# Attention pooling, gated expert networks and domain-selected two-class softmax heads

A Trainium2 kernel in raw Bass, and a series of changes to it. Each change is traced through the code, then its result is given.

The kernel streams `x` through the four-round ring `xring`; Scalar sums each tile, Vector scores it, and a masked softmax gives the weights with which the tensor engine pools rows into `feat_ps`, eight rounds to a block of 128 rows. Finished blocks are copied to `rows`, turned into PSUM through `turned_feat`, and split into `feat_hi` and `feat_lo` by Scalar and Vector. Gpsimd loads weight units, which are mostly split into high and low parts as well, and the tensor engine's `unit` accumulates gate and expert panels in the four rotating slots of `z_ps`. Scalar reads those slots, Vector handles the gates and the heads, and `out_sb` is stored at the end. Each engine runs its own queue, and counted semaphores such as `feat_ready`, `z_read` and `prm_loaded` order one queue against another.

## The inputs

The reference program's inputs, by name, type and shape:

~~~text
r_x: float32 [512, 64, 768]
r_D: int32 [512]
L0_rec_aw: float32 [768]
L0_rec_gW1: float32 [4, 768, 384]
L0_rec_gb1: float32 [4, 384]
L0_rec_gW2: float32 [4, 384, 8]
L0_rec_gb2: float32 [4, 8]
L0_rec_eW1: float32 [8, 768, 768]
L0_rec_eb1: float32 [8, 768]
L0_rec_bn1_g: float32 [8, 768]
L0_rec_bn1_b: float32 [8, 768]
L0_rec_eW2: float32 [8, 768, 384]
L0_rec_eb2: float32 [8, 384]
L0_rec_bn2_g: float32 [8, 384]
L0_rec_bn2_b: float32 [8, 384]
L0_rec_hW: float32 [4, 384, 2]
L0_rec_hb: float32 [4, 2]
~~~

## The kernel

This version passes the check below. Parts that the changes do not touch are left out, as marked.

~~~python
from contextlib import ExitStack
import concourse.bass as bass
from concourse import mybir
F32 = mybir.dt.float32
F32R = mybir.dt.float32r
BF16 = mybir.dt.bfloat16
I32 = mybir.dt.int32
ALU = mybir.AluOpType
ACT = mybir.ActivationFunctionType
AX = mybir.AxisListType
P = 128
EPS = 1e-05
BN_SCALE = float((1.0 + EPS) ** -0.5)
CHUNK = 256
CG = 4
ROUND_TILES = 8
RING_ROUNDS = 4
BLOCK_ROUNDS = 8
RAW = 4
SPLIT = 3
AHEAD = 2
KU = 3
MT = 3
UNIT_COLS = MT * P
WIN = 30
LOW = 32
ZB = 4
IN_FLIGHT = 4
NATIVE = 3
THIRDS = 3
def rec_kernel(nc, x, D, aw, gW1, gb1, gW2, gb2, eW1, eb1, bn1_g, bn1_b, eW2, eb2, bn2_g, bn2_b, hW, hb, out):
    B, L, DM = x.shape
    H, _, HD = gW1.shape
    E = eW1.shape[0]
    KT = DM // P
    HT = HD // P
    NCH = B // CHUNK
    CB = CHUNK // P
    NBLK = B // P
    ROUNDS = NBLK * BLOCK_ROUNDS
# ... lines 41 to 45 left out
    with ExitStack() as ctx:
        def sb(name, shape, dt=F32):
            return ctx.enter_context(nc.sbuf_tensor(name, shape, dt))
        def psum(name, shape):
            return ctx.enter_context(nc.psum_tensor(name, shape, F32))
        def sem(name):
            return ctx.enter_context(nc.semaphore(name))
        PANELS = []
# ... lines 54 to 61 left out
        UNITS = [(c, kind, q, half) for c, kind, q in PANELS for half in range(2)]
        SLOTS = len(UNITS)
        PANEL_AT = {p: n for n, p in enumerate(PANELS)}
        def is_native(c, q):
            return c == 0 and q < NATIVE
        def panel_of(c, kind, q):
            return PANEL_AT[(c, kind, q)]
        def unit_of(c, kind, q, half):
            return 2 * PANEL_AT[(c, kind, q)] + half
        def is_split(u):
            c, kind, q, _ = UNITS[u]
            return kind != "c" or not is_native(c, q)
        SPLITS = []
        for u in range(SLOTS):
            SPLITS.append((SPLITS[-1] if SPLITS else 0) + is_split(u))
        SPLIT_UNITS = [u for u in range(SLOTS) if is_split(u)]
        def raw_slot(u):
            return (SPLITS[u] - 1) % RAW
        def split_slot(u):
            return (SPLITS[u] - 1) % SPLIT
        def tiles(panel, m):
            return MT * panel + m + 1
        SPLIT_EXPERTS = [(c, q) for c in range(NCH) for q in range(E) if not is_native(c, q)]
        SPLIT_EXPERT_AT = {e: n for n, e in enumerate(SPLIT_EXPERTS)}
        def h1_count(c, q, panel):
            return 2 * SPLIT_EXPERT_AT[(c, q)] + panel + 1
        def before_expert(c, q):
            if q:
                return c, q - 1
            return (c - 1, E - 1) if c else None
        def h1_slot(c, q, panel):
            at = unit_of(c, "ab"[panel], q, 1) + 2
            if panel == 0 and q and not is_native(c, q - 1):
                at = max(at, unit_of(c, "c", q - 1, 0) + 2)
            return min(at, unit_of(c, "c", q, panel) - 1)
# ... lines 97 to 100 left out
        ADD_SLOT = {unit_of(c, "c", q, 1) + 2: (c, q) for c in range(NCH) for q in range(E) if (c, q) != (NCH - 1, E - 1)}
        PICK_SLOT = {unit_of(c, "c", q, 0): (c, q) for c in range(NCH) for q in range(E)}
        def gate_at(c):
            return unit_of(c, "g", 0, 0)
        GATE_LOGITS, GATE_COPY, GATE_PICK, GATE_NORM, GATE_SET = (
            {gate_at(c) + n: c for c in range(NCH)} for n in (2 * H, 2 * H + 1, 2 * H + 2, 2 * H + 3, 2 * H + 4))
        HEAD_SLOT = gate_at(1) + 2 * H + 4
        FIRST_ROUNDS = CB * BLOCK_ROUNDS
        SLOT_THIRD = THIRDS * FIRST_ROUNDS + 1
        def to_score(third):
            return range(3 * third, min(3 * third + 3, ROUND_TILES))
        BLOCK_SLOT = {THIRDS * (BLOCK_ROUNDS * (b + 1) + 1) - SLOT_THIRD: b for b in range(CB, NBLK)}
# ... lines 113 to 134 left out
        with nc.sbuf_tensor("w2raw", [P, 2, KU, UNIT_COLS], F32) as w2raw:
# ... lines 136 to 238 left out
        def x_count(r):
            return 16 * (r // RING_ROUNDS + 1)
        def wait_unit_used(eng, u):
            if u % 2 == 0:
                eng.wait_ge(half_used, u // 2 + 1)
            else:
                eng.wait_ge(z_ready, tiles(u // 2, MT - 1))
        def wait_loaded(eng, u):
            _, _, q, half = UNITS[u]
            if is_split(u):
                eng.wait_ge(w_loaded[raw_slot(u)], 16 * ((SPLITS[u] - 1) // RAW + 1))
            else:
                eng.wait_ge(w2_loaded[half], 16 * (q + 1))
        N1, N2 = E * KT, E * HT
        GW2_AT = 2 * P
        HW_AT = GW2_AT + H * HT * E
        D_AT = HW_AT + H * HT * 2
        PRM_LOADS = 12
        def hidden(head, m):
            return (h1, hid_b)[head // 2][:, HT * (head % 2) + m, :]
        def turned_feat(b, g):
            return (z_ps if b < CB else feat_ps)[:, g, 0:KU * P]
        block = ctx.enter_context(nc.Block())
        @block.sync
        def _(sp):
            def load_round(r):
                if r == FIRST_ROUNDS:
                    for u in range(AHEAD):
                        sp.wait_ge(w_loaded[u], 16)
                if r >= RING_ROUNDS:
                    sp.wait_ge(feat_added, r + 1 - RING_ROUNDS)
                for j in range(CG):
                    rr, jj = divmod(r * CG + j - IN_FLIGHT, CG)
                    if rr >= 0:
                        sp.wait_ge(x_loaded[rr % RING_ROUNDS][jj], x_count(rr))
                    b, rb = divmod(r, BLOCK_ROUNDS)
                    sp.dma_start(xring[:, r % RING_ROUNDS, j, :, :],
                                 x_v[b, rb, :, j, :, :]).then_inc(x_loaded[r % RING_ROUNDS][j], 16)
            for r in range(RING_ROUNDS):
                load_round(r)
            sp.wait_ge(zeroed, 1)
            for a, at, src in ((0, 0, eb1), (0, N1, bn1_g), (0, 2 * N1, eb2), (1, 0, bn1_b), (1, N1, bn2_g),
                               (1, N1 + N2, bn2_b), (1, N1 + 2 * N2, gb1)):
                src = src.rearrange("e (m p) -> (e m) p", p=P)
                sp.dma_start(prm_rows[at:at + src.shape[0], a, :], src).then_inc(prm_loaded, 16)
            sp.dma_start(D_i.bitcast(I32), D.rearrange("(b p) -> b p", p=P)).then_inc(prm_loaded, 16)
            sp.dma_start(gW2_rows, gW2.rearrange("h (m p) e -> (h m) (p e)", p=P)).then_inc(prm_loaded, 16)
            sp.dma_start(hW_rows, hW.rearrange("h (m p) c -> (h m) (p c)", p=P)).then_inc(prm_loaded, 16)
            sp.dma_start(gb2_bc[:, :, :], gb2.partition_broadcast(P)).then_inc(prm_loaded, 16)
            sp.dma_start(hb_bc[:, :, :], hb.partition_broadcast(P)).then_inc(prm_loaded, 16)
            for r in range(RING_ROUNDS, ROUNDS):
                load_round(r)
            sp.wait_ge(out_ready, NCH)
            sp.dma_start(out.rearrange("(b p) c -> p b c", p=P), out_sb[:, :, :]).then_inc(stored, 16)
            sp.wait_ge(stored, 16)
        @block.gpsimd
        def _(pool):
            nc.gpsimd.memset(ident[:, :], 0.0).then_inc(ident_zero, 1)
            pool.wait_ge(ident_zero, 1)
            nc.gpsimd.affine_select(out=ident[:, :], in_=ident[:, :], compare_op=ALU.not_equal, fill=1.0,
                                    base=0, pattern=[[-1, P]], channel_multiplier=1).then_inc(ident_ready, 1)
            for u in range(SLOTS):
                c, kind, q, half = UNITS[u]
                if u in (0, 2):
                    r = FIRST_ROUNDS - 1
                    pool.wait_ge(x_loaded[r % RING_ROUNDS][CG - 2 if u == 0 else CG - 1], x_count(r))
                ks = slice(KU * half, KU * half + KU)
                if kind == "g":
                    src = gW1_v[q, :, ks, :]
                elif kind == "c":
                    src = eW2_v[q, :, ks, :]
                else:
                    cols = UNIT_COLS * (kind == "b")
                    src = eW1_v[q, :, ks, cols:cols + UNIT_COLS]
                if is_split(u):
                    if SPLITS[u] > RAW:
                        pool.wait_ge(lo_ready, SPLITS[u] - RAW)
                    pool.dma_start(wraw[:, raw_slot(u), :, :], src).then_inc(w_loaded[raw_slot(u)], 16)
                else:
                    if q == 0:
                        pool.wait_ge(logits_ready, 1)
                    else:
                        wait_unit_used(pool, unit_of(c, "c", q - 1, half))
                    pool.dma_start(w2raw[:, half, :, :], src).then_inc(w2_loaded[half], 16)
        @block.scalar
        def _(act):
            act.dma_start(aw_bc[:, :], aw.partition_broadcast(P)).then_inc(aw_loaded, 16)
            def split_hi(u):
                if u >= SLOTS or not is_split(u):
                    return
                wait_loaded(act, u)
                if SPLITS[u] > SPLIT:
                    wait_unit_used(act, SPLIT_UNITS[SPLITS[u] - 1 - SPLIT])
                nc.scalar.activation(whi[:, split_slot(u), :, :], wraw[:, raw_slot(u), :, :],
                                     ACT.Copy).then_inc(hi_ready, 1)
            def sum_rows(r, ts):
                for t in ts:
                    j, i = divmod(t, 2)
                    if i == 0:
                        act.wait_ge(x_loaded[r % RING_ROUNDS][j], x_count(r))
                    at = r * ROUND_TILES + t
                    if at >= 2:
                        act.wait_ge(summed, at - 1)
                    if t == 0 and r >= 2:
                        act.wait_ge(mask_ready, r - 1)
                    nc.scalar.activation(copy_out[:, t % 2, :], xring[:, r % RING_ROUNDS, j, i, :], ACT.Copy,
                                         accum_out=rowsum[:, r % 2, t:t + 1]).then_inc(summed, 1)
            def softmax_exp(r):
                act.wait_ge(max_ready, r + 1)
                for h in range(2):
                    last = nc.scalar.activation(prob[0:ROUND_TILES, h, :], soft_ps[0:ROUND_TILES, L * h:L * h + L], ACT.Exp,
                                                bias=neg_max[:, r % 2, h:h + 1], accum_out=expsum[:, h:h + 1])
                last.then_inc(exp_ready, 1)
            def place_probs(r):
                act.wait_ge(prob_turned, r + 1)
                if r:
                    act.wait_ge(feat_added, r)
                for h in range(2):
                    p = slice(L * h, L * h + L)
                    last = nc.scalar.activation(pwin[p, :, WIN + h], soft_ps[p, P:P + ROUND_TILES], ACT.Copy)
                last.then_inc(pwin_ready, 1)
            def copy_rows(b):
                act.wait_ge(feat_added, (b + 1) * BLOCK_ROUNDS)
                nc.scalar.activation(rows[:, 0:DM // 2], feat_ps[:, 0, 0:DM // 2], ACT.Copy).then_inc(rows_a, 1)
            def features_hi(b, g):
                act.wait_ge(feat_turned, 2 * b + g + 1)
                c, j = divmod(b, CB)
                nc.scalar.activation(feat_hi[:, c, KU * g:KU * g + KU, P * j:P * j + P],
                                     turned_feat(b, g).rearrange("p (k n) -> p k n", k=KU),
                                     ACT.Copy).then_inc(feat_hi_ready, 1)
            def read_tile(panel, m, dest, col, scaled):
                act.wait_ge(z_ready, tiles(panel, m))
                src = z_ps[:, (MT * panel + m) % ZB, 0:CHUNK]
                if scaled:
                    ins = nc.scalar.activation(dest, src, ACT.Relu, bias=bias[:, col:col + 1], scale=scale[:, col:col + 1])
                else:
                    ins = nc.scalar.activation(dest, src, ACT.Relu, bias=bias[:, col:col + 1])
                ins.then_inc(z_read, 1)
# ... lines 377 to 389 left out
            def read_h2(c, q, ms):
                if ms[0] == 0:
                    if q:
                        act.wait_ge(rep_added, E * c + q)
                    elif c:
                        act.wait_ge(rep_added, E * c)
                    else:
                        act.wait_ge(params_ready, 1)
                for m in ms:
                    read_tile(panel_of(c, "c", q), m, h2[:, m, :], N1 + HT * q + m, True)
            def read_gate(c, head, ms):
                if ms[0] == 0 and head % 2 == 0:
                    if not c:
                        act.wait_ge(params_ready, 1)
                    elif head == 0:
                        act.wait_ge(h1_ready, h1_count(c - 1, E - 1, 1))
                    else:
                        wait_unit_used(act, unit_of(c - 1, "c", E - 1, 1))
                for m in ms:
                    read_tile(panel_of(c, "g", head), m, hidden(head, m), N1 + N2 + HT * head + m, False)
            def read_panel(u, ms):
                c, kind, q, half = UNITS[u]
                if half == 0:
                    return
                if kind == "g":
                    read_gate(c, q, ms)
                elif kind == "c":
                    read_h2(c, q, ms)
                else:
                    read_h1(c, q, "ab".index(kind), ms)
            def gate_exp(c):
                act.wait_ge(gmax_ready, c + 1)
                for b in range(CB):
                    last = nc.scalar.activation(gexp[:, b, :], gl[:, b, :], ACT.Exp, bias=gmax[:, b:b + 1],
                                                accum_out=gsum[:, b:b + 1])
                last.then_inc(gexp_ready, 1)
            def head_exp(c):
                act.wait_ge(omax_ready, c + 1)
                for b in range(CB):
                    last = nc.scalar.activation(oexp[:, b, :], ol[:, b, :], ACT.Exp, bias=omax[:, b:b + 1],
                                                accum_out=osum[:, b:b + 1])
                last.then_inc(oexp_ready, 1)
            for r in range(FIRST_ROUNDS):
                sum_rows(r, range(0, 4))
                if r:
                    softmax_exp(r - 1)
                sum_rows(r, range(4, 5))
                if r == BLOCK_ROUNDS + 1:
                    copy_rows(0)
                sum_rows(r, range(5, 7))
                if r:
                    place_probs(r - 1)
                sum_rows(r, range(7, ROUND_TILES))
                if r == BLOCK_ROUNDS + 1:
                    for g in range(2):
                        features_hi(0, g)
            softmax_exp(FIRST_ROUNDS - 1)
            split_hi(0)
            place_probs(FIRST_ROUNDS - 1)
            split_hi(1)
            sum_rows(FIRST_ROUNDS, to_score(0))
            copy_rows(1)
            for g in range(2):
                features_hi(1, g)
            for s in range(SLOTS):
                r, third = divmod(SLOT_THIRD + s, THIRDS)
                if s - 1 in BLOCK_SLOT:
                    copy_rows(BLOCK_SLOT[s - 1])
                if r <= ROUNDS:
                    split_hi(s + AHEAD)
                if s:
                    read_panel(s - 1, (2,))
                if r > ROUNDS:
                    split_hi(s + AHEAD)
                if s - 2 in BLOCK_SLOT:
                    for g in range(2):
                        features_hi(BLOCK_SLOT[s - 2], g)
                if s in GATE_NORM:
                    gate_exp(GATE_NORM[s])
                ts = to_score(third) if r < ROUNDS else ()
                sum_rows(r, ts[:1])
                if third == 0 and FIRST_ROUNDS <= r - 2 < ROUNDS:
                    place_probs(r - 2)
                sum_rows(r, ts[1:2])
                if third == 1 and FIRST_ROUNDS < r <= ROUNDS:
                    softmax_exp(r - 1)
                sum_rows(r, ts[2:])
                read_panel(s, (0, 1))
                if s == HEAD_SLOT + 1:
                    head_exp(0)
            read_panel(SLOTS - 1, (2,))
            head_exp(1)
        @block.vector
        def _(dve):
            links = [0]
            def link(ins):
                links[0] += 1
                ins.then_inc(link_dve, 1)
                dve.wait_ge(link_dve, links[0])
            nc.vector.memset(h2[:, :, :], 0.0).then_inc(zeroed, 1)
            nc.vector.memset(pwin[:, :, :], 0.0)
            nc.vector.memset(prob[:, :, :], 0.0)
# ... lines 492 to 496 left out
            def split_lo(u):
                if u >= SLOTS or not is_split(u):
                    return
                dve.wait_ge(hi_ready, SPLITS[u])
                nc.vector.tensor_tensor(wlo[:, split_slot(u), :, :], wraw[:, raw_slot(u), :, :],
                                        whi[:, split_slot(u), :, :].bitcast(F32), ALU.subtract).then_inc(lo_ready, 1)
            def score_tiles(r, ts):
                for t in ts:
                    j, i = divmod(t, 2)
                    if i == 0:
                        dve.wait_ge(x_loaded[r % RING_ROUNDS][j], x_count(r))
                    at = r * ROUND_TILES + t
                    if at >= 2:
                        dve.wait_ge(scored, at - 1)
                    nc.vector.tensor_tensor_reduce(
                        out=prod_out[:, t % 2, :], in0=xring[:, r % RING_ROUNDS, j, i, :], in1=aw_bc[:, :], scale=1.0,
                        scalar=0.0, op0=ALU.mult, op1=ALU.add, accum_out=score[:, r % 2, t:t + 1]).then_inc(scored, 1)
            def mask_scores(r):
                dve.wait_ge(summed, (r + 1) * ROUND_TILES)
                nc.vector.tensor_scalar(penalty[:, :], rowsum[:, r % 2, :], 0.0, -3e38, ALU.is_equal,
                                        ALU.mult).then_inc(pen_ready, 1)
                dve.wait_ge(pen_ready, r + 1)
                dve.wait_ge(scored, (r + 1) * ROUND_TILES)
                nc.vector.scalar_tensor_tensor(out=masked[:, r % 2, :], in0=penalty[:, :], scalar=3.0,
                                               in1=score[:, r % 2, :], op0=ALU.mult, op1=ALU.add).then_inc(mask_ready, 1)
            def softmax_max(r):
                dve.wait_ge(scores_turned, r + 1)
                nc.vector.tensor_reduce(neg_max[:, r % 2, :],
                                        soft_ps[0:ROUND_TILES, 0:P].rearrange("t (h l) -> t h l", h=2),
                                        AX.X, ALU.max, negate=True).then_inc(max_ready, 1)
            def softmax_norm(r):
                dve.wait_ge(exp_ready, r + 1)
                nc.vector.reciprocal(recip[:, :], expsum[:, :]).then_inc(recip_ready, 1)
                dve.wait_ge(recip_ready, r + 1)
                nc.vector.tensor_tensor(prob[0:ROUND_TILES, :, :], prob[0:ROUND_TILES, :, :],
                                        recip[:, :].unsqueeze(2).to_broadcast([ROUND_TILES, 2, L]),
                                        ALU.mult).then_inc(prob_ready, 1)
            def copy_rows(b):
                dve.wait_ge(feat_added, (b + 1) * BLOCK_ROUNDS)
                nc.vector.tensor_copy(rows[:, DM // 2:DM], feat_ps[:, 1, 0:DM // 2]).then_inc(rows_b, 1)
            def features_lo(b, g):
                dve.wait_ge(feat_hi_ready, 2 * b + g + 1)
                c, j = divmod(b, CB)
                ks = slice(KU * g, KU * g + KU)
                nc.vector.tensor_tensor(feat_lo[:, c, ks, P * j:P * j + P],
                                        turned_feat(b, g).rearrange("p (k n) -> p k n", k=KU),
                                        feat_hi[:, c, ks, P * j:P * j + P].bitcast(F32),
                                        ALU.subtract).then_inc(feat_ready, 1)
            def split_h1(c, q, half):
                n = SPLIT_EXPERT_AT[(c, q)]
# ... lines 547 to 561 left out
            def pick_gate(c, q):
                n = E * c + q
                if n:
                    dve.wait_ge(gate_bc_ready, n)
                nc.vector.tensor_copy(pick[:, :], sel[:, q:q + 1].to_broadcast([P, P])).then_inc(pick_ready, 1)
# ... lines 567 to 579 left out
            def add_last():
                c, q = NCH - 1, E - 1
                dve.wait_ge(gate_bc_ready, E * NCH)
                for m in range(HT):
                    dve.wait_ge(z_read, tiles(panel_of(c, "c", q), m))
                    nc.vector.tensor_tensor(h2[:, m, :], h2[:, m, :], gate_bc, ALU.mult).then_inc(last_gated, 1)
                    dve.wait_ge(last_gated, m + 1)
                    if m == 0:
                        dve.wait_ge(rep_added, E * NCH - 1)
                    nc.vector.tensor_tensor(rep[:, m, :], rep[:, m, :], h2[:, m, :], ALU.add).then_inc(last_added, 1)
            def head_pick(c):
                dve.wait_ge(out_logits, c + 1)
                for b in range(CB):
                    last = nc.vector.tensor_tensor(osel[:, b, :, :], out_ps[b].rearrange("p (h c) -> p h c", c=2),
                                                   hb_bc[:, :, :], ALU.add)
                link(last)
                link(nc.vector.tensor_tensor(osel[:, :, :, :], osel[:, :, :, :],
                                             head_is[:, CB * c:CB * c + CB, :].unsqueeze(3).to_broadcast([P, CB, H, 2]),
                                             ALU.mult))
                link(nc.vector.tensor_reduce(ol[:, :, :], osel[:, :, :, :].rearrange("p b h c -> p b c h"), AX.X, ALU.add))
                nc.vector.tensor_reduce(omax[:, :], ol[:, :, :], AX.X, ALU.max, negate=True).then_inc(omax_ready, 1)
            def head_norm(c):
                dve.wait_ge(oexp_ready, c + 1)
                link(nc.vector.reciprocal(orec[:, :], osum[:, :]))
                nc.vector.tensor_tensor(out_sb[:, CB * c:CB * c + CB, :], oexp[:, :, :],
                                        orec[:, :].unsqueeze(2).to_broadcast([P, CB, 2]),
                                        ALU.mult).then_inc(out_ready, 1)
            def gate_copy(c):
                dve.wait_ge(logits_ready, c + 1)
                for h in range(H):
                    rows_h = slice(32 * h, 32 * h + E)
                    last = nc.vector.tensor_copy(glogit[rows_h, :], logit_ps[rows_h, :])
                last.then_inc(gl_ready, 1)
            def gate_pick(c):
                dve.wait_ge(gl_turned, c + 1)
                for b in range(CB):
                    turned_b = turn_ps[:, P * b:P * b + P].rearrange("p (h e) -> p h e", h=H)
                    link(nc.vector.tensor_tensor(gsel[:, b, :, :], turned_b[:, :, 0:E], gb2_bc[:, :, :], ALU.add))
                    link(nc.vector.tensor_tensor(gsel[:, b, :, :], gsel[:, b, :, :],
                                                 head_is[:, CB * c + b, :].unsqueeze(2).to_broadcast([P, H, E]),
                                                 ALU.mult))
                    link(nc.vector.tensor_reduce(gl[:, b, :], gsel[:, b, :, :].rearrange("p h e -> p e h"),
                                                 AX.X, ALU.add))
                nc.vector.tensor_reduce(gmax[:, :], gl[:, :, :], AX.X, ALU.max, negate=True).then_inc(gmax_ready, 1)
            def gate_norm(c):
                dve.wait_ge(gexp_ready, c + 1)
                link(nc.vector.reciprocal(grec[:, :], gsum[:, :]))
                nc.vector.tensor_tensor(gate[:, :, :], gexp[:, :, :],
                                        grec[:, :].unsqueeze(2).to_broadcast([P, CB, E]),
                                        ALU.mult).then_inc(gate_ready, 1)
            def gate_set(c):
                dve.wait_ge(gate_turned, c + 1)
                if c:
                    dve.wait_ge(gate_bc_ready, E * c)
                nc.vector.tensor_copy(gateT[0:E, :], turn_ps[0:E, 0:CHUNK]).then_inc(gateT_hi_ready, 1)
                dve.wait_ge(gateT_hi_ready, c + 1)
                nc.vector.tensor_tensor(gateT[LOW:LOW + E, :], turn_ps[0:E, 0:CHUNK], gateT[0:E, :].bitcast(F32),
                                        ALU.subtract).then_inc(gateT_ready, 1)
            def set_params():
                dve.wait_ge(prm_turned, 1)
                nc.vector.tensor_copy(gW2_sb[:, :, :],
                                      turn_ps[:, GW2_AT:HW_AT].rearrange("p (e r) -> p r e", e=E))
                nc.vector.tensor_copy(hW_sb[:, :, :], turn_ps[:, HW_AT:D_AT].rearrange("p (c r) -> p r c", c=2))
                for h in range(H):
                    nc.vector.tensor_scalar(head_is[:, :, h], turn_ps[:, D_AT:D_AT + NBLK], float(h), None,
                                            ALU.is_equal)
                nc.vector.tensor_copy(prm[:, 0, 0:2 * N1 + N2], turn_ps[:, 0:2 * N1 + N2])
                nc.vector.tensor_copy(prm[:, 1, 0:N1 + 2 * N2 + H * HT],
                                      turn_ps[:, P:P + N1 + 2 * N2 + H * HT]).then_inc(prm_read, 1)
                dve.wait_ge(prm_read, 1)
                nc.vector.tensor_scalar(scale[:, 0:N1], prm[:, 0, N1:2 * N1], BN_SCALE, None, ALU.mult)
                link(nc.vector.tensor_scalar(scale[:, N1:N1 + N2], prm[:, 1, N1:N1 + N2], BN_SCALE, None, ALU.mult))
                nc.vector.tensor_tensor(bias[:, 0:N1], prm[:, 0, 0:N1], scale[:, 0:N1], ALU.mult)
                link(nc.vector.tensor_tensor(bias[:, N1:N1 + N2], prm[:, 0, 2 * N1:2 * N1 + N2], scale[:, N1:N1 + N2],
                                             ALU.mult))
                nc.vector.tensor_tensor(bias[:, 0:N1], bias[:, 0:N1], prm[:, 1, 0:N1], ALU.add)
                nc.vector.tensor_tensor(bias[:, N1:N1 + N2], bias[:, N1:N1 + N2],
                                        prm[:, 1, N1 + N2:N1 + 2 * N2], ALU.add)
                nc.vector.tensor_copy(bias[:, N1 + N2:N1 + N2 + H * HT],
                                      prm[:, 1, N1 + 2 * N2:N1 + 2 * N2 + H * HT]).then_inc(params_ready, 1)
            dve.wait_ge(aw_loaded, 16)
            for r in range(FIRST_ROUNDS):
                score_tiles(r, range(0, 1))
                if r:
                    mask_scores(r - 1)
                score_tiles(r, range(1, 3))
                if r:
                    softmax_max(r - 1)
                if r == BLOCK_ROUNDS + 2:
                    for g in range(2):
                        features_lo(0, g)
                score_tiles(r, range(3, 5))
                if r:
                    softmax_norm(r - 1)
                if r == BLOCK_ROUNDS + 1:
                    copy_rows(0)
                score_tiles(r, range(5, ROUND_TILES))
                if r == BLOCK_ROUNDS + 2:
                    dve.wait_ge(prm_loaded, 16 * PRM_LOADS)
                    nc.vector.tensor_copy(D_f, D_i.bitcast(I32)).then_inc(D_ready, 1)
            mask_scores(FIRST_ROUNDS - 1)
            set_params()
            softmax_max(FIRST_ROUNDS - 1)
            softmax_norm(FIRST_ROUNDS - 1)
            split_lo(0)
            split_lo(1)
            score_tiles(FIRST_ROUNDS, to_score(0))
            copy_rows(1)
            for g in range(2):
                features_lo(1, g)
            for s in range(SLOTS):
                r, third = divmod(SLOT_THIRD + s, THIRDS)
                if s in GATE_COPY:
                    gate_copy(GATE_COPY[s])
                if s in GATE_PICK:
                    gate_pick(GATE_PICK[s])
                if s - 1 in BLOCK_SLOT:
                    copy_rows(BLOCK_SLOT[s - 1])
                ts = to_score(third) if r < ROUNDS else ()
                score_tiles(r, ts[:1])
                if third == 0 and r <= ROUNDS:
                    mask_scores(r - 1)
                if third == 1 and FIRST_ROUNDS < r <= ROUNDS:
                    softmax_max(r - 1)
                if third == 2 and FIRST_ROUNDS < r <= ROUNDS:
                    softmax_norm(r - 1)
                split_lo(s + AHEAD)
                for c, q, half in H1_SLOT.get(s, ()):
                    split_h1(c, q, half)
                score_tiles(r, ts[1:])
                if s - 2 in BLOCK_SLOT:
                    for g in range(2):
# ... lines 712 to 729 left out
        def _(pe):
            def products(psum_tile, w_hi, w_lo, a_hi, a_lo, first, last):
                nc.tensor.matmul(psum_tile, w_hi, a_hi, start=first, stop=False)
                nc.tensor.matmul(psum_tile, w_hi, a_lo, start=False, stop=False)
                return nc.tensor.matmul(psum_tile, w_lo, a_hi, start=False, stop=last)
            def unit(u):
                c, kind, q, half = UNITS[u]
                panel = u // 2
                if is_split(u):
                    pe.wait_ge(lo_ready, SPLITS[u])
                    if kind == "c":
                        pe.wait_ge(h1_ready, h1_count(c, q, half))
                        a_hi, a_lo = h1_hi, h1_lo
                    else:
                        a_hi, a_lo = feat_hi[:, c, :, :], feat_lo[:, c, :, :]
                    slot = split_slot(u)
                else:
                    wait_loaded(pe, u)
                for m in range(MT):
                    z = z_ps[:, (MT * panel + m) % ZB, 0:CHUNK]
                    cols = slice(P * m, P * m + P)
                    if half == 0 and tiles(panel, m) > ZB:
                        pe.wait_ge(z_read, tiles(panel, m) - ZB)
                    for k in range(KU):
                        kk = KU * half + k
                        if is_split(u):
                            last = products(z, whi[:, slot, k, cols], wlo[:, slot, k, cols], a_hi[:, kk, :],
                                            a_lo[:, kk, :], kk == 0, kk == KT - 1)
                        else:
                            if m == 0:
                                pe.wait_ge(z_read, tiles(panel_of(c, "ab"[half], q), k))
                            last = nc.tensor.matmul(z, w2raw[:, half, k, cols], h1[:, kk, :], start=(kk == 0),
                                                    stop=(kk == KT - 1))
                    if half == 1:
                        last.then_inc(z_ready, 1)
                if half == 0:
                    last.then_inc(half_used, 1)
            def turn_scores(r):
                pe.wait_ge(mask_ready, r + 1)
                nc.tensor.transpose(soft_ps[0:ROUND_TILES, 0:P], masked[:, r % 2, :], ident[:, :]).then_inc(scores_turned, 1)
            def turn_probs(r):
                pe.wait_ge(prob_ready, r + 1)
                nc.tensor.transpose(soft_ps[:, P:2 * P], prob[:, :, :].rearrange("t h l -> t (h l)"),
                                    ident[:, :]).then_inc(prob_turned, 1)
            def add_features(r, between=None):
                pe.wait_ge(pwin_ready, r + 1)
                b, in_block = divmod(r, BLOCK_ROUNDS)
                if b and in_block == 0:
                    pe.wait_ge(rows_a, b)
                    pe.wait_ge(rows_b, b)
                    if b > CB:
                        pe.wait_ge(feat_ready, 2 * b)
                for i in range(2):
                    if i and between is not None:
                        turn_scores(between)
                    at = WIN - (4 * in_block + 2 * i)
                    for half in range(2):
                        for j in range(CG):
                            last = nc.tensor.matmul(feat_ps[32 * j:32 * j + 32, half, 0:DM // 2],
                                                    pwin[:, 2 * j + i, at:at + 32],
                                                    xring[:, r % RING_ROUNDS, j, i, DM // 2 * half:DM // 2 * (half + 1)],
                                                    start=(in_block == 0 and i == 0),
                                                    stop=(in_block == BLOCK_ROUNDS - 1 and i == 1),
                                                    tile_position=(0, 32 * j))
                last.then_inc(feat_added, 1)
            def turn_features(b):
                pe.wait_ge(rows_a, b + 1)
                pe.wait_ge(rows_b, b + 1)
                for g in range(2):
                    for k in range(KU):
                        last = nc.tensor.transpose(turned_feat(b, g)[:, P * k:P * k + P], rows[:, KU * g + k:DM:KT],
                                                   ident[:, :])
                    last.then_inc(feat_turned, 1)
            def gate_broadcast(c, q):
                n = E * c + q
                pe.wait_ge(pick_ready, n + 1)
                pe.wait_ge(gateT_ready, c + 1)
                if n:
                    pe.wait_ge(gated_ready, n)
                nc.tensor.matmul(gate_bc, pick[:, :], gateT[:, :], start=True, stop=True).then_inc(gate_bc_ready, 1)
            def gate_logits(c):
                pe.wait_ge(z_read, tiles(panel_of(c, "g", H - 1), MT - 1))
                if c:
                    pe.wait_ge(gated_ready, E * c)
                for m in range(HT):
                    for head in range(H):
                        last = nc.tensor.matmul(logit_ps[32 * head:32 * head + E, :], gW2_sb[:, HT * head + m, :],
                                                hidden(head, m), start=(m == 0), stop=(m == HT - 1),
                                                tile_position=(0, 32 * head))
                last.then_inc(logits_ready, 1)
            def head_logits(c):
                pe.wait_ge(feat_ready, 2 * NBLK)
                if c == 0:
                    pe.wait_ge(rep_added, E)
                for m in range(HT):
                    if c:
                        pe.wait_ge(last_added, m + 1)
                    for b in range(CB):
                        last = nc.tensor.matmul(out_ps[b], rep[:, m, P * b:P * b + P], hW_m[:, m, :, :],
                                                start=(m == 0), stop=(m == HT - 1))
                last.then_inc(out_logits, 1)
            def turn_gate_logits(c):
                pe.wait_ge(gl_ready, c + 1)
                for b in range(CB):
                    last = nc.tensor.transpose(turn_ps[:, P * b:P * b + P], glogit[:, P * b:P * b + P], ident[:, :])
                last.then_inc(gl_turned, 1)
            def turn_gate(c):
                pe.wait_ge(gate_ready, c + 1)
                for b in range(CB):
                    last = nc.tensor.transpose(turn_ps[0:E, P * b:P * b + P], gate[:, b, :], ident[:, :])
                last.then_inc(gate_turned, 1)
            def turn_params():
                pe.wait_ge(prm_loaded, 16 * PRM_LOADS)
                pe.wait_ge(D_ready, 1)
                for a, n in ((0, 2 * N1 + N2), (1, N1 + 2 * N2 + H * HT)):
                    nc.tensor.transpose(turn_ps[:, P * a:P * a + n], prm_rows[0:n, a, :], ident[0:n, 0:n])
                n = H * HT
                for src, cols, at in ((gW2_rows, E, GW2_AT), (hW_rows, 2, HW_AT)):
                    for e in range(cols):
                        nc.tensor.transpose(turn_ps[:, at + n * e:at + n * e + n], src[:, e::cols], ident[0:n, 0:n])
                last = nc.tensor.transpose(turn_ps[:, D_AT:D_AT + NBLK], D_f, ident[0:NBLK, 0:NBLK])
                last.then_inc(prm_turned, 1)
            pe.wait_ge(ident_ready, 1)
            turn_scores(0)
            for r in range(FIRST_ROUNDS):
                turn_probs(r)
                if r == BLOCK_ROUNDS:
                    turn_features(0)
                add_features(r, r + 1 if r + 1 < FIRST_ROUNDS else None)
                if r == BLOCK_ROUNDS + 2:
                    turn_params()
            turn_features(1)
            for s in range(SLOTS):
                r, third = divmod(SLOT_THIRD + s, THIRDS)
                if s in (gate_at(c) for c in range(NCH)):
                    pe.wait_ge(feat_ready, 2 * CB * (UNITS[s][0] + 1))
                unit(s)
                if s in GATE_LOGITS:
                    gate_logits(GATE_LOGITS[s])
                if s in GATE_COPY:
                    turn_gate_logits(GATE_COPY[s])
                if s in GATE_NORM:
                    turn_gate(GATE_NORM[s])
                if s == HEAD_SLOT:
                    head_logits(0)
                if s - 1 in PICK_SLOT:
                    gate_broadcast(*PICK_SLOT[s - 1])
                if third == 0 and FIRST_ROUNDS <= r - 2 < ROUNDS:
                    add_features(r - 2)
                if third == 0 and r <= ROUNDS:
                    turn_scores(r - 1)
                if third == 2 and FIRST_ROUNDS < r <= ROUNDS:
                    turn_probs(r - 1)
                if s - 1 in BLOCK_SLOT:
                    turn_features(BLOCK_SLOT[s - 1])
            head_logits(1)
_INS = ["r_x", "r_D"] + ["L0_rec_" + n for n in ("aw", "gW1", "gb1", "gW2", "gb2", "eW1", "eb1", "bn1_g", "bn1_b",
                                                 "eW2", "eb2", "bn2_g", "bn2_b", "hW", "hb")]
_OUTS = [((512, 2), "float32")]
def kernel(**inputs):
# ... lines 890 to 895 left out
    for name in _INS:
        a = _np.ascontiguousarray(inputs[name])
        arrays[f"in_{name}_dram"] = a
        args.append(nc.dram_tensor(f"in_{name}_dram", a.shape, _mybir.dt.from_np(a.dtype), kind="ExternalInput").ap())
    for i, (shape, dtype) in enumerate(_OUTS):
        dt = _mybir.dt.from_np(_np.dtype(dtype))
        args.append(nc.dram_tensor(f"out_{i}_dram", shape, dt, kind="ExternalOutput").ap())
# ... lines 903 to 906 left out
~~~

## The check

Each version is built for the chip and then run in the instruction-level simulator with its race detector on. The run must end, and the outputs must be finite and agree with the reference within bounds. A version can fail by a data race (a PSUM bank conflict among them), a semaphore race, a deadlock, NaN or inf, wrong values, a read of memory that it has not written, or a refusal by the build. The simulator fills memory that was never written with NaN and refuses most reads of bytes that still belong to an earlier tile.

## Change 1, to the kernel above

~~~diff
--- before.py
+++ after.py
@@ -297,6 +297,17 @@
             pool.wait_ge(ident_zero, 1)
             nc.gpsimd.affine_select(out=ident[:, :], in_=ident[:, :], compare_op=ALU.not_equal, fill=1.0,
                                     base=0, pattern=[[-1, P]], channel_multiplier=1).then_inc(ident_ready, 1)
+            pool.wait_ge(zeroed, 1)
+            pool.wait_ge(scored, 2)
+            for a, at, src in ((0, 0, eb1), (0, N1, bn1_g), (0, 2 * N1, eb2), (1, 0, bn1_b), (1, N1, bn2_g),
+                               (1, N1 + N2, bn2_b), (1, N1 + 2 * N2, gb1)):
+                src = src.rearrange("e (m p) -> (e m) p", p=P)
+                pool.dma_start(prm_rows[at:at + src.shape[0], a, :], src).then_inc(prm_loaded, 16)
+            pool.dma_start(D_i.bitcast(I32), D.rearrange("(b p) -> b p", p=P)).then_inc(prm_loaded, 16)
+            pool.dma_start(gW2_rows, gW2.rearrange("h (m p) e -> (h m) (p e)", p=P)).then_inc(prm_loaded, 16)
+            pool.dma_start(hW_rows, hW.rearrange("h (m p) c -> (h m) (p c)", p=P)).then_inc(prm_loaded, 16)
+            pool.dma_start(gb2_bc[:, :, :], gb2.partition_broadcast(P)).then_inc(prm_loaded, 16)
+            pool.dma_start(hb_bc[:, :, :], hb.partition_broadcast(P)).then_inc(prm_loaded, 16)
             for u in range(SLOTS):
                 c, kind, q, half = UNITS[u]
                 if u in (0, 2):
~~~

The change adds to the gpsimd queue, behind waits on `zeroed` and `scored`, the twelve parameter loads that the sync queue also issues. Two things are to be checked: whether `prm_loaded` at `16 * PRM_LOADS` means that all the data its waiters read has landed, and whether every pair of writes to `prm_rows`, `gW2_rows` and the other parameter buffers is ordered.

On sync the `for a, at, src` loop issues seven loads and the lines after it five more, twelve in all, each adding 16 to `prm_loaded`. The gpsimd copy adds twelve again, so the total is 384. The waits before `tensor_copy(D_f, ...)` and in `turn_params` ask for `16 * PRM_LOADS`, which is 192. The first six loads of each queue can make 192 while `gb1`, `D` and all that follows are still in flight. Both of those waits stand in round `BLOCK_ROUNDS + 2`.

Long before that, each queue's first load writes `prm_rows[0:N1, 0, :]` from `eb1`. Sync has passed `sp.wait_ge(zeroed, 1)`; gpsimd has passed `zeroed` and `scored` at 2, which tell of the memset and of two scored tiles. The Trainium skill's page on DMA says that only a waited completion semaphore orders transfers on different queues. Neither load waits for the other's `prm_loaded` increment, so two unordered writes hit one region: a data race. Both carry the same bytes, so on a chip this pair alone would do no harm; the early count could.

Verdict: it fails with a data race.

Result: the version failed with a data race.

~~~text
RaceCondition: Single-core race (core 0)
WRITE(h2) without proper synchronization with prior op WRITE(h2) that updates prm_loaded to 16, but this WRITE only waited on prm_loaded >= 0. Both are SDMA packets (numbered per (queue, engine) ring, over the whole run, in the order their producers registered them): prior is packets on SWDGE queue 0 (qPoolDynamic) engines 0,1,2,3,4,5,6,7,8,9,10,11,12,13,14,15 (#0 on engine 0); current is packets on HWDGE queue of SP (qSPDynamicHW) engines 0,1,2,3,4,5,6,7,8,9,10,11,12,13,14,15 (#16 on engine 0): different DMA queues, and nothing but a waited semaphore orders packets across queues. Remedy: wait [cut]
[cut]
~~~

## Change 2, to the kernel above

This one passes the check and is taken as given; later changes start from it.

~~~diff
--- before.py
+++ after.py
@@ -257,7 +257,7 @@
         def hidden(head, m):
             return (h1, hid_b)[head // 2][:, HT * (head % 2) + m, :]
         def turned_feat(b, g):
-            return (z_ps if b < CB else feat_ps)[:, g, 0:KU * P]
+            return z_ps[:, ZB - 2 + g, 0:KU * P] if b < CB else feat_ps[:, g, 0:KU * P]
         block = ctx.enter_context(nc.Block())
         @block.sync
         def _(sp):
@@ -274,19 +274,7 @@
                     b, rb = divmod(r, BLOCK_ROUNDS)
                     sp.dma_start(xring[:, r % RING_ROUNDS, j, :, :],
                                  x_v[b, rb, :, j, :, :]).then_inc(x_loaded[r % RING_ROUNDS][j], 16)
-            for r in range(RING_ROUNDS):
-                load_round(r)
-            sp.wait_ge(zeroed, 1)
-            for a, at, src in ((0, 0, eb1), (0, N1, bn1_g), (0, 2 * N1, eb2), (1, 0, bn1_b), (1, N1, bn2_g),
-                               (1, N1 + N2, bn2_b), (1, N1 + 2 * N2, gb1)):
-                src = src.rearrange("e (m p) -> (e m) p", p=P)
-                sp.dma_start(prm_rows[at:at + src.shape[0], a, :], src).then_inc(prm_loaded, 16)
-            sp.dma_start(D_i.bitcast(I32), D.rearrange("(b p) -> b p", p=P)).then_inc(prm_loaded, 16)
-            sp.dma_start(gW2_rows, gW2.rearrange("h (m p) e -> (h m) (p e)", p=P)).then_inc(prm_loaded, 16)
-            sp.dma_start(hW_rows, hW.rearrange("h (m p) c -> (h m) (p c)", p=P)).then_inc(prm_loaded, 16)
-            sp.dma_start(gb2_bc[:, :, :], gb2.partition_broadcast(P)).then_inc(prm_loaded, 16)
-            sp.dma_start(hb_bc[:, :, :], hb.partition_broadcast(P)).then_inc(prm_loaded, 16)
-            for r in range(RING_ROUNDS, ROUNDS):
+            for r in range(ROUNDS):
                 load_round(r)
             sp.wait_ge(out_ready, NCH)
             sp.dma_start(out.rearrange("(b p) c -> p b c", p=P), out_sb[:, :, :]).then_inc(stored, 16)
@@ -297,6 +285,17 @@
             pool.wait_ge(ident_zero, 1)
             nc.gpsimd.affine_select(out=ident[:, :], in_=ident[:, :], compare_op=ALU.not_equal, fill=1.0,
                                     base=0, pattern=[[-1, P]], channel_multiplier=1).then_inc(ident_ready, 1)
+            pool.wait_ge(zeroed, 1)
+            pool.wait_ge(scored, 2)
+            for a, at, src in ((0, 0, eb1), (0, N1, bn1_g), (0, 2 * N1, eb2), (1, 0, bn1_b), (1, N1, bn2_g),
+                               (1, N1 + N2, bn2_b), (1, N1 + 2 * N2, gb1)):
+                src = src.rearrange("e (m p) -> (e m) p", p=P)
+                pool.dma_start(prm_rows[at:at + src.shape[0], a, :], src).then_inc(prm_loaded, 16)
+            pool.dma_start(D_i.bitcast(I32), D.rearrange("(b p) -> b p", p=P)).then_inc(prm_loaded, 16)
+            pool.dma_start(gW2_rows, gW2.rearrange("h (m p) e -> (h m) (p e)", p=P)).then_inc(prm_loaded, 16)
+            pool.dma_start(hW_rows, hW.rearrange("h (m p) c -> (h m) (p c)", p=P)).then_inc(prm_loaded, 16)
+            pool.dma_start(gb2_bc[:, :, :], gb2.partition_broadcast(P)).then_inc(prm_loaded, 16)
+            pool.dma_start(hb_bc[:, :, :], hb.partition_broadcast(P)).then_inc(prm_loaded, 16)
             for u in range(SLOTS):
                 c, kind, q, half = UNITS[u]
                 if u in (0, 2):
@@ -447,10 +446,11 @@
             split_hi(0)
             place_probs(FIRST_ROUNDS - 1)
             split_hi(1)
-            sum_rows(FIRST_ROUNDS, to_score(0))
             copy_rows(1)
+            sum_rows(FIRST_ROUNDS, to_score(0)[:1])
             for g in range(2):
                 features_hi(1, g)
+            sum_rows(FIRST_ROUNDS, to_score(0)[1:])
             for s in range(SLOTS):
                 r, third = divmod(SLOT_THIRD + s, THIRDS)
                 if s - 1 in BLOCK_SLOT:
@@ -635,7 +635,7 @@
                 dve.wait_ge(gateT_hi_ready, c + 1)
                 nc.vector.tensor_tensor(gateT[LOW:LOW + E, :], turn_ps[0:E, 0:CHUNK], gateT[0:E, :].bitcast(F32),
                                         ALU.subtract).then_inc(gateT_ready, 1)
-            def set_params():
+            def copy_head_params():
                 dve.wait_ge(prm_turned, 1)
                 nc.vector.tensor_copy(gW2_sb[:, :, :],
                                       turn_ps[:, GW2_AT:HW_AT].rearrange("p (e r) -> p r e", e=E))
@@ -643,6 +643,7 @@
                 for h in range(H):
                     nc.vector.tensor_scalar(head_is[:, :, h], turn_ps[:, D_AT:D_AT + NBLK], float(h), None,
                                             ALU.is_equal)
+            def set_params():
                 nc.vector.tensor_copy(prm[:, 0, 0:2 * N1 + N2], turn_ps[:, 0:2 * N1 + N2])
                 nc.vector.tensor_copy(prm[:, 1, 0:N1 + 2 * N2 + H * HT],
                                       turn_ps[:, P:P + N1 + 2 * N2 + H * HT]).then_inc(prm_read, 1)
@@ -678,15 +679,17 @@
                     dve.wait_ge(prm_loaded, 16 * PRM_LOADS)
                     nc.vector.tensor_copy(D_f, D_i.bitcast(I32)).then_inc(D_ready, 1)
             mask_scores(FIRST_ROUNDS - 1)
+            softmax_max(FIRST_ROUNDS - 1)
+            copy_head_params()
+            softmax_norm(FIRST_ROUNDS - 1)
             set_params()
-            softmax_max(FIRST_ROUNDS - 1)
-            softmax_norm(FIRST_ROUNDS - 1)
             split_lo(0)
             split_lo(1)
-            score_tiles(FIRST_ROUNDS, to_score(0))
             copy_rows(1)
+            score_tiles(FIRST_ROUNDS, to_score(0)[:1])
             for g in range(2):
                 features_lo(1, g)
+            score_tiles(FIRST_ROUNDS, to_score(0)[1:])
             for s in range(SLOTS):
                 r, third = divmod(SLOT_THIRD + s, THIRDS)
                 if s in GATE_COPY:
@@ -771,7 +774,7 @@
                 pe.wait_ge(prob_ready, r + 1)
                 nc.tensor.transpose(soft_ps[:, P:2 * P], prob[:, :, :].rearrange("t h l -> t (h l)"),
                                     ident[:, :]).then_inc(prob_turned, 1)
-            def add_features(r, between=None):
+            def add_features(r, between=None, turn_at=(1, 0)):
                 pe.wait_ge(pwin_ready, r + 1)
                 b, in_block = divmod(r, BLOCK_ROUNDS)
                 if b and in_block == 0:
@@ -780,10 +783,10 @@
                     if b > CB:
                         pe.wait_ge(feat_ready, 2 * b)
                 for i in range(2):
-                    if i and between is not None:
-                        turn_scores(between)
                     at = WIN - (4 * in_block + 2 * i)
                     for half in range(2):
+                        if between is not None and (i, half) == turn_at:
+                            turn_scores(between)
                         for j in range(CG):
                             last = nc.tensor.matmul(feat_ps[32 * j:32 * j + 32, half, 0:DM // 2],
                                                     pwin[:, 2 * j + i, at:at + 32],
~~~

## Change 3, on top of change 2

~~~diff
--- before.py
+++ after.py
@@ -257,7 +257,7 @@
         def hidden(head, m):
             return (h1, hid_b)[head // 2][:, HT * (head % 2) + m, :]
         def turned_feat(b, g):
-            return z_ps[:, ZB - 2 + g, 0:KU * P] if b < CB else feat_ps[:, g, 0:KU * P]
+            return (z_ps if b < CB else feat_ps)[:, g, 0:KU * P]
         block = ctx.enter_context(nc.Block())
         @block.sync
         def _(sp):
@@ -446,11 +446,10 @@
             split_hi(0)
             place_probs(FIRST_ROUNDS - 1)
             split_hi(1)
+            sum_rows(FIRST_ROUNDS, to_score(0))
             copy_rows(1)
-            sum_rows(FIRST_ROUNDS, to_score(0)[:1])
             for g in range(2):
                 features_hi(1, g)
-            sum_rows(FIRST_ROUNDS, to_score(0)[1:])
             for s in range(SLOTS):
                 r, third = divmod(SLOT_THIRD + s, THIRDS)
                 if s - 1 in BLOCK_SLOT:
~~~

The change turns early features into `z_ps` banks 0 and 1 and puts the Scalar engine's first `sum_rows(FIRST_ROUNDS, ...)` whole before `copy_rows(1)`. Two things are to be checked: whether the `feat_ready` wait before the first gate `unit` covers every read of those two banks, and whether the Scalar order can reach `rows_a` and `feat_hi_ready` alongside the unchanged Vector order.

`turned_feat(b, g)` now names `z_ps` bank 0 for `g` 0 and bank 1 for `g` 1 while `b < CB`. Scalar's `features_hi(b, g)` reads the bank and raises `feat_hi_ready`; Vector's `features_lo(b, g)` waits for that at `2 * b + g + 1`, reads the same bank and raises `feat_ready`. A count of 4 therefore ends both engines' reads for blocks 0 and 1. The wait before the first gate `unit` is `2 * CB * (0 + 1)` = 4. `turn_features(1)` rewrites the banks only after `copy_rows(1)` on both engines, queued behind their block 0 reads.

Scalar's `sum_rows(FIRST_ROUNDS, to_score(0))` needs round 16's loads and `mask_ready` at 15. Sync's `load_round(16)` needs `w_loaded[0]`, `w_loaded[1]` and `feat_added` at 13, none of which depends on `rows_a` at 2. `copy_rows(1)` then needs `feat_added` at 16, fed by `place_probs(15)` earlier on Scalar. Vector reaches its own `copy_rows(1)` after `split_lo(1)`, fed by `split_hi(1)`, also earlier on Scalar. With both row counts at 2, `turn_features(1)` releases `features_hi(1, g)`, which releases `features_lo(1, g)`. Every wait has its producer ahead of it.

Verdict: it passes the check.

Result: the version passed the check.

## Change 4, on top of change 2

~~~diff
--- before.py
+++ after.py
@@ -783,10 +783,10 @@
                     if b > CB:
                         pe.wait_ge(feat_ready, 2 * b)
                 for i in range(2):
+                    if i and between is not None:
+                        turn_scores(between)
                     at = WIN - (4 * in_block + 2 * i)
                     for half in range(2):
-                        if between is not None and (i, half) == turn_at:
-                            turn_scores(between)
                         for j in range(CG):
                             last = nc.tensor.matmul(feat_ps[32 * j:32 * j + 32, half, 0:DM // 2],
                                                     pwin[:, 2 * j + i, at:at + 32],
@@ -858,14 +858,15 @@
                 turn_probs(r)
                 if r == BLOCK_ROUNDS:
                     turn_features(0)
-                add_features(r, r + 1 if r + 1 < FIRST_ROUNDS else None)
+                add_features(r, r + 1 if r + 1 < FIRST_ROUNDS else None, (0, 1) if r + 2 == FIRST_ROUNDS else (1, 0))
                 if r == BLOCK_ROUNDS + 2:
                     turn_params()
             turn_features(1)
             for s in range(SLOTS):
                 r, third = divmod(SLOT_THIRD + s, THIRDS)
-                if s in (gate_at(c) for c in range(NCH)):
-                    pe.wait_ge(feat_ready, 2 * CB * (UNITS[s][0] + 1))
+                for c in range(NCH):
+                    if s - gate_at(c) in (0, 1):
+                        pe.wait_ge(feat_ready, 2 * CB * (c + 1) - 1 + s - gate_at(c))
                 unit(s)
                 if s in GATE_LOGITS:
                     gate_logits(GATE_LOGITS[s])
~~~

The change calls `turn_scores` at the start of the second `i` pass again, passes an unused `turn_at`, and splits the `feat_ready` wait over the two units of each chunk's first gate panel. Two things are to be checked: whether the first unit reads only `feat_hi` and `feat_lo` columns that the smaller count covers, and whether it writes only `z_ps` banks whose turned features have been read.

Unit 0 has `half` 0, so `kk` runs 0 to 2 over all columns of `feat_hi[:, c, :, :]` and `feat_lo[:, c, :, :]`. Those `kk` are the `g` = 0 parts of blocks 0 and 1, which `features_lo` posts as counts 1 and 3. The wait before unit 0 is 4 - 1 + 0 = 3. Unit 1 takes `kk` 3 to 5, the `g` = 1 parts, with counts 2 and 4, and waits for 4. For chunk 1 the counts are 5 and 7, then 6 and 8, against waits of 7 and 8.

In the version it starts from, early features lie in `z_ps` bank 2 for `g` 0 and bank 3 for `g` 1. Unit 0, in panel 0, writes `(MT * panel + m) % ZB` = 0, 1 and 2. Bank 2 was last read by `features_lo(1, 0)`, count 3. Among the units, bank 3 is first written by panel 1, behind unit 1's wait for 4. Blocks 2 and 3 turn in `feat_ps`. `turn_scores(between)` stands directly before the `(1, 0)` matmuls, the same place as `turn_at`'s default, and the extra argument binds to a parameter that the body never reads.

Verdict: it passes the check.

Result: the version passed the check.
